# A change to a kernel

A Trainium2 kernel in raw Bass. Each change is traced through the code before it is run; then its result is given, and at the end why.

## The inputs

From the reference program:

~~~python
kernel_name = 'mk_sandwich_d1_jaxref_r4_da72ca'
_drawn_inputs = setup_inputs
def setup_inputs(seed: int=0):
    np.random.seed(seed)
    _w = jnp.asarray
    def _L0_attn_setup():
        import jax, jax.numpy as jnp
        import numpy as np
        DIM = 256
        DIM_HEAD = 64
        HEADS = DIM // DIM_HEAD
        B, N = (2, 512)
        LN_EPS = 1e-05
        RMS_EPS = 1e-08
        def _rmsnorm(x, gamma):
            d = x.shape[-1]
            norm = jnp.linalg.norm(x, axis=-1, keepdims=True) * d ** (-0.5)
            return x / jnp.maximum(norm, RMS_EPS) * gamma
        def _layernorm(x, gamma, beta):
            mu = jnp.mean(x, axis=-1, keepdims=True)
            var = jnp.var(x, axis=-1, keepdims=True)
            return (x - mu) * jax.lax.rsqrt(var + LN_EPS) * gamma + beta
        key = jax.random.key(seed)
        ks = jax.random.split(key, 8)
        s = DIM ** (-0.5)
        return {'x': jax.random.normal(ks[0], (B, N, DIM), dtype=jnp.float32), 'ln_gamma': jnp.ones((DIM,), jnp.float32), 'ln_beta': jnp.zeros((DIM,), jnp.float32), 'q_gamma': jnp.ones((DIM_HEAD,), jnp.float32), 'k_gamma': jnp.ones((DIM_HEAD,), jnp.float32), 'w_q': jax.random.normal(ks[1], (DIM, DIM), jnp.float32) * s, 'w_k': jax.random.normal(ks[2], (DIM, DIM), jnp.float32) * s, 'w_v': jax.random.normal(ks[3], (DIM, DIM), jnp.float32) * s, 'w_o': jax.random.normal(ks[4], (DIM, DIM), jnp.float32) * s, 'b_o': jnp.zeros((DIM,), jnp.float32)}
    _L0_attn_in = _L0_attn_setup()
    def _L0_ffn_setup():
        import jax, jax.numpy as jnp
        import numpy as np
        B, S, H, E = (2, 2048, 256, 8)
        SCALE = 0.5
        key = jax.random.key(seed)
        k1, k2 = jax.random.split(key)
        x = jax.random.normal(k1, (B, S, H), dtype=jnp.float32)
        gate_w = jax.random.normal(k2, (E, H), dtype=jnp.float32) * 0.02
        coeff = SCALE * (1.0 + 0.05 * jnp.arange(E, dtype=jnp.float32))
        expert_w = coeff[:, None, None] * jnp.eye(H, dtype=jnp.float32)
        return {'x': x, 'gate_w': gate_w, 'expert_w': expert_w}
    _L0_ffn_in = _L0_ffn_setup()
    _d = {'L0_attn_x': _L0_attn_in['x'], 'L0_attn_ln_gamma': _L0_attn_in['ln_gamma'], 'L0_attn_ln_beta': _L0_attn_in['ln_beta'], 'L0_attn_q_gamma': _L0_attn_in['q_gamma'], 'L0_attn_k_gamma': _L0_attn_in['k_gamma'], 'L0_attn_w_q': _L0_attn_in['w_q'], 'L0_attn_w_k': _L0_attn_in['w_k'], 'L0_attn_w_v': _L0_attn_in['w_v'], 'L0_attn_w_o': _L0_attn_in['w_o'], 'L0_attn_b_o': _L0_attn_in['b_o'], 'L0_ffn_gate_w': _L0_ffn_in['gate_w'], 'L0_ffn_expert_w': _L0_ffn_in['expert_w']}
    _x0 = _d['L0_attn_x']
    _d['L0_attn_x'] = jax.random.normal(jax.random.fold_in(jax.random.key(seed), 1), (2, 2048, 256), dtype=_x0.dtype)
    del _x0
    return _d
def setup_inputs(seed=0):
    import zlib
    import numpy as np
    out = dict(_drawn_inputs(seed))
    spreads = {'L0_attn_ln_gamma': (1.0, 0.2),
     'L0_attn_ln_beta': (0.0, 0.1),
     'L0_attn_q_gamma': (1.0, 0.2),
     'L0_attn_k_gamma': (1.0, 0.2),
     'L0_attn_b_o': (0.0, 0.1)}
    factors = {}
    for name, (base, spread) in spreads.items():
        noise = np.random.default_rng([zlib.crc32(name.encode()), seed]).standard_normal(out[name].shape)
        drawn = base * np.exp(spread * noise) if base else spread * noise
        out[name] = jnp.asarray(drawn.astype(out[name].dtype))
    for name, factor in factors.items():
        out[name] = (out[name] * factor).astype(out[name].dtype)
    return out
~~~

## The kernel

This version passes the check below. Parts that the changes do not touch are left out, as marked.

~~~python
import math
from contextlib import ExitStack
import concourse.bass as bass
from concourse import mybir
def build(nc, x, wqkvT, woT, weT, wgT, ln_gamma, ln_beta, q_gamma, k_gamma, b_o, out):
    f32, f32r, f16, u32 = mybir.dt.float32, mybir.dt.float32r, mybir.dt.float16, mybir.dt.uint32
    ALU, ACT, AX = mybir.AluOpType, mybir.ActivationFunctionType, mybir.AxisListType
    P = 128
    NB, N, D = x.shape
    DH = q_gamma.shape[0]
    H = D // DH
    KH = D // P
    NE = wgT.shape[1]
    NT = N // P
    TG = 4
    NG = NT // TG
    QB = 1024
    NQB = N // QB
    QT = QB // P
    BANK = 512
    STEPS = NQB * NT
    LAG = 6
    OUT = 2
    NEF, NHI, NLO = 6, 6, 4
    VW = DH + 1 + DH
# ... lines 26 to 28 left out
    KSCALE = 32.0
    QMAX = 512.0
    TOP = 10.5
# ... lines 32 to 35 left out
    PASSES = [(0, 0, 2), (0, 2, 4), (1, 0, 2), (1, 2, 3), (1, 3, 4)]
# ... lines 37 to 39 left out
    NRT, NOT, NU = 8, 6, 4
    DG = D + NE
    NP = NT // 2
    with ExitStack() as ctx:
        def sb(name, shape, dt):
            return ctx.enter_context(nc.sbuf_tensor(name, shape, dt))
# ... lines 46 to 51 left out
        q_T = sb("q_T", [P, H * N], f16)
# ... lines 53 to 56 left out
        e_h, e_l = (sb(n, [P, 4, QB], f16) for n in ("e_h", "e_l"))
# ... lines 58 to 63 left out
        whole = [e_f[:, i, :] for i in range(4)]
        whole += [x_all[:, XT + i * TG:XT + (i + 1) * TG, :].rearrange("p t d -> p (t d)") for i in range(NEF - 4)]
        high = [e_h[:, i, :] for i in range(4)] + [e_x[:, i, :] for i in range(2)]
        low = [e_l[:, i, :] for i in range(NLO)]
# ... lines 68 to 80 left out
        at = 0
# ... lines 82 to 84 left out
        ident = sb("ident", [P, P], f32)
        ident16 = sb("ident16", [P, P], f16)
        ones = sb("ones", [P, P], f32)
# ... lines 88 to 100 left out
        gq = sb("gq", [P, DH], f32)
# ... lines 102 to 108 left out
        ss, nr, nm, rn = (sb(n, [P, 2 * H], f32) for n in ("ss", "nr", "nm", "rn"))
        warm = sb("warm", [P, 1], f32)
        rcol = sb("rcol", [P, 2 * H], f32)
        qn2 = sb("qn2", [P, NT, H], f32)
# ... lines 113 to 119 stand in the diff
        def scratch(at, shape, rows=P):
            n = math.prod(shape)
            a = e_f2[0:rows, at:at + n]
# ... lines 123 to 146 left out
        def bank(i, n=1):
            return banks[:, i * BANK:(i + n) * BANK]
        ps_S = [bank(2 * i, 2) for i in range(3)]
# ... lines 150 to 154 left out
        ps_VG = [bank(4)[:, 0:DG], bank(5)[:, 0:DG]]
        ps_TQ = bank(6).bitcast(f16)[:, 0:H * P]
        ps_TK = bank(7).bitcast(f16)[:, 0:2 * H * P]
        ps_Y = [[bank(2 + i % 2 * 2 + t)[:, 0:DG] for t in range(2)] for i in range(NP)]
        ps_R = bank(6)[:, D:D + MT * NE].rearrange("p (t e) -> p t e", e=NE)
        ps_C = bank(6)[:, D + MT * NE:D + (MT + 1) * NE]
        ps_TX = [bank(i).rearrange("p (k t c) -> p k t c", k=KH, t=2) for i in range(2)]
        ps_U = [bank(2 + i).rearrange("p (t c) -> p t c", t=2) for i in range(NU)]
        ps_T3 = [bank(i).rearrange("p (k t c) -> p k t c", k=KH, t=2) for i in range(2)]
        ps_WT = bank(6).rearrange("p (k n) -> p k n", k=KH)
        ps_BT = bank(7)[:, 0:KH]
        ps_WG = bank(7)[:, 16:16 + KH * NE].rearrange("p (k e) -> p k e", k=KH)
# ... lines 167 to 172 stand in the diff
        raw_wqkv = raw_q[:, 0:KH * 3 * D].rearrange("p (k n) -> p k n", k=KH)
        raw_wo = raw_q[:, KH * 3 * D:KH * 4 * D].rearrange("p (k n) -> p k n", k=KH)
        raw_wg = sb("raw_wg", [P, KH, NE], f32)
        CQ, CESC, CV, CIV = (c_[:, i:i + 1] for i in range(4))
        tmp = [c_[:, i:i + 1] for i in range(4, 16)]
        def sems(names):
            return [sem("s_" + n) for n in names.split()]
        s_x, s_small, s_wq, s_wo, s_we, s_init, s_sc = (sem("s_" + n) for n in "x small wq wo we init sc".split())
        s_rt = [sem(f"s_rt{i}") for i in range(NRT)]
        s_o = [sem(f"s_o{i}") for i in range(NOT)]
        s_cast = [sem(f"s_cast{i}") for i in range(NHI)]
        s_id, s_ones, s_wf, s_qg, s_q2 = sems("id ones wf qg q2")
# ... lines 185 to 191 stand in the diff
        s_E, s_EhA, s_ah, s_y2, s_r1, s_r2, s_xn, s_weh = sems("E EhA ah y2 r1 r2 xn weh")
        s_hh, s_us, s_ur, s_warm = sems("hh us ur warm")
        s_prepP, s_T, s_P, s_T2, s_mxT, s_mxB = sems("prepP T P T2 mxT mxB")
        s_S, s_PV, s_T3, s_Y, s_R, s_TX, s_U, s_WT, s_WG = sems("S PV T3 Y R TX U WT WG")
# ... lines 196 to 198 left out
        def after(eng, signal, count):
            if count > 0:
                eng.wait_ge(signal, count)
# ... lines 202 to 208 left out
        def groups(body):
            for gi in range(NG):
                body(gi, first=gi == 0, last=gi == NG - 1)
        ALL = H * STEPS
        END = 4
        def act_casts(s):
            return s % ALL == ALL - 3 or s % 8 == 7 and s % ALL < ALL - END
        def dve_casts(s):
            return s % ALL >= ALL - END and not act_casts(s)
        def dma_casts(s):
            return not act_casts(s) and not dve_casts(s)
        def casts(by, s):
            return sum(by(i) for i in range(s + 1))
        def slot_casts(s):
            return sum(dma_casts(i) for i in range(s % NHI, s + 1, NHI))
        block = ctx.enter_context(nc.Block())
        @block.sync
        def _(sp):
            sp.dma_start(x_all[:, 0:TG, :], x_d[:, 0:TG, :]).then_inc(s_x, 16)
            sp.dma_start(raw_wqkv, wqkvT.rearrange("(k p) n -> p k n", p=P)).then_inc(s_wq, 16)
            sp.dma_start(raw_wg[:, :, :], wgT.rearrange("(k p) n -> p k n", p=P)).then_inc(s_small, 16)
            for dst, src in ((qg_row, q_gamma), (kg_row, k_gamma)):
                sp.dma_start(dst[:, :], src.partition_broadcast(P)).then_inc(s_small, 16)
            sp.dma_start(bo_row[:, :], b_o.partition_broadcast(2)).then_inc(s_small, 16)
            sp.dma_start(raw_wo, woT.rearrange("(k p) n -> p k n", p=P)).then_inc(s_wo, 16)
            for gi in range(1, NG):
                after(sp, s_x, gi * 16)
                sp.dma_start(x_all[:, gi * TG:(gi + 1) * TG, :], x_d[:, gi * TG:(gi + 1) * TG, :]).then_inc(s_x, 16)
            after(sp, s_tid, TIDS)
            sp.dma_start(rows_d.rearrange("(s p) w -> p s w", p=P).bitcast(u32), spread(absent[:, :], 1, NSL)).then_inc(s_init, 16)
            for b in range(0, NB):
                for i in range(NEF - 4):
                    at = XT + i * TG
                    after(sp, s_El, max(s for s in range((b + 1) * ALL) if s % NEF == 4 + i) + 1)
                    sp.dma_start(x_all[:, at:at + TG, :], x_d[:, b * NT + at:b * NT + at + TG, :]).then_inc(s_xr, 16)
                for gi in range(NG if b + 1 < NB else 0):
                    g = (b + 1) * NG + gi
                    after(sp, s_xn, (g - NG + 1) * TG)
                    after(sp, s_xr, (b + 1) * (NEF - 4) * 16)
                    after(sp, s_x, g * 16)
                    sp.dma_start(x_all[:, gi * TG:(gi + 1) * TG, :], x_d[:, g * TG:(g + 1) * TG, :]).then_inc(s_x, 16)
            after(sp, s_sc, NB * NT * 16)
            for q in range(NPR):
                if q >= NRT:
                    after(sp, s_o[(q - NRT) % NOT], ((q - NRT) // NOT + 1) * 32)
                sp.dma_start(rt[q % NRT], rows_d[q * 2 * P:(q + 1) * 2 * P, :].rearrange("(t p) w -> p t w", p=P)).then_inc(s_rt[q % NRT], 16)
            for i in range(NOT):
                after(sp, s_o[i], len(range(i, NPR, NOT)) * 32)
        @block.gpsimd
        def _(pool):
            for m in (ident, ident16):
                pool.memset(m[:, :], 0.0).then_inc(s_id, 1)
            pool.memset(ones[:, :], 1.0).then_inc(s_ones, 1)
# ... lines 262 to 264 left out
            for i in range(2 * H):
                pool.memset(rcol[:, i:i + 1], 1.0 if i < H else 1.0 / KSCALE).then_inc(s_ones, 1)
            pool.memset(v_mm[:, :, DH:DH + 1], 1.0).then_inc(s_ones, 1)
# ... lines 268 to 290 left out
            def add_identity(w):
# ... lines 292 to 296 left out
                pool.tensor_tensor(diagonal, diagonal, ident[:, :], ALU.add).then_inc(s_wI, 1)
            def low_expert(w):
                e, k = w // KH, w % KH
                half, cols = half_expert(w), slice(e * D, (e + 1) * D)
                after(pool, s_weh, w + 1)
                pool.tensor_tensor(half, half, wmean[:, w:w + 1].to_broadcast([P, D]), ALU.add).then_inc(s_wr, 1)
                after(pool, s_wr, w + 1)
                pool.tensor_tensor(we_l[:, k, cols], half, we_h[:, k, cols].bitcast(f32), ALU.subtract).then_inc(s_wl2, 1)
            after(pool, s_const, 1)
            for b in range(0, NB):
                for gi in range(0, NG):
                    for t in range(TG):
# ... lines 309 to 311 left out
                        after(pool, s_qkn, n + 1)
                        pool.tensor_tensor(qv, qv, spread(gq[:, :], 1, H), ALU.mult).then_inc(s_qg, 1)
                        after(pool, s_qg, n + 1)
                        after(pool, s_qs, n)
                        pool.tensor_tensor(q_sq[:, :], qn, qn, ALU.mult).then_inc(s_q2, 1)
                        if n == 0:
                            after(pool, s_wh, KH + 2)
                            pool.tensor_tensor(wo_l[:, :, 0:D], raw_wo, wo_h[:, :, 0:D].bitcast(f32), ALU.subtract).then_inc(s_wf, 1)
                        if b == 0:
# ... lines 321 to 330 stand in the diff
                        if s < NHI:
                            after(pool, s_init, 16)
                        pool.dma_start(high[s % NHI], whole[s % NEF]).then_inc(s_cast[s % NHI], 16)
                def name_tokens(gi):
                    pool.tensor_copy(x1_all[:, gi * TG:(gi + 1) * TG, D + 2].bitcast(u32), tid[:, (b * NG + gi) * TG:(b * NG + gi + 1) * TG]).then_inc(s_tid, 1)
                def scatter(p):
                    _, ga, gb = PASSES[p]
                    after(pool, s_pg, p * PAGE + PAGE)
                    after(pool, s_xn, (b * NG + gb) * TG)
                    after(pool, s_tid, TIDS + b * NG + gb)
                    after(pool, s_init, 16)
# ... lines 342 to 344 left out
                after(pool, s_S, (b + 1) * ALL)
# ... lines 346 to 356 left out
        def _(act):
# ... lines 358 to 361 left out
            act.activation(warm[:, :], ones[:, 0:1], ACT.Sqrt).then_inc(s_prepA, 1)
# ... lines 363 to 392 left out
            for b in range(0, NB):
                def root(g):
# ... lines 395 to 401 left out
                def squares(n, at, t):
# ... lines 403 to 405 left out
                    act.activation(v_mm[:, at * H:(at + 1) * H, 0:DH], ps_V[t % 2].rearrange("p (h d) -> p h d", h=H),
                                   ACT.Copy, scale=CV).then_inc(s_vh, 1)
                    act.activation(x_gate[:, at, :], ps_VG[t % 2][:, D:], ACT.Copy,
                                   scale=sd[:, n // TG % 2, t:t + 1]).then_inc(s_vh, 1)
                def high_expert(w):
                    e, k = w // KH, w % KH
                    after(act, s_wm, 2 * w + 2)
                    act.activation(we_h[:, k, e * D:(e + 1) * D], raw_we[:, k, e * D:(e + 1) * D], ACT.Identity,
                                   bias=wmean[:, w:w + 1]).then_inc(s_weh, 1)
                def norms(n):
                    after(act, s_ss, n + 1)
                    act.activation(nr[:, :], ss[:, :], ACT.Sqrt, scale=1.0 / DH).then_inc(s_nr, 1)
                def high_qk(n, t):
                    qn, qs = qk_n[t % 2], qk_s[t % 2]
                    after(act, s_qg, n + 1)
                    after(act, s_T2, n - 1)
                    for first, at in ((0, 2 * DH), (H, 0)) if swapped(n % NT) else ((0, 0), (H, 2 * DH)):
                        act.activation(qs[:, first:, at:at + DH], qn[:, first * DH:].rearrange("p (h d) -> p h d", d=DH), ACT.Copy).then_inc(s_hi, 1)
                def move_q(n, at):
                    if n == 0:
                        after(act, s_wf, 2)
                    after(act, s_T2, n + 1)
                    act.activation(q_T[:, :].rearrange("p (h n) -> p h n", h=H)[:, :, at * P:(at + 1) * P],
                                   ps_TQ.rearrange("p (h n) -> p h n", h=H), ACT.Copy).then_inc(s_qe, 1)
                def move_k(n, at):
                    if b:
                        after(act, s_sc, b * NT * 16)
# ... lines 433 to 438 stand in the diff
                        n, at = g * TG + t, gi * TG + t
                        squares(n, at, t)
                        if not (first and t < 1):
                            high_qk(n - 1, t - 1)
                        norms(n)
                        if t == 0 and not last:
                            root(g + 1)
                        if n == 0:
                            transposed_output_weights()
                        if n == 1:
                            gate_of_output()
                        if b == 0 and n >= 2:
# ... lines 451 to 457 stand in the diff
                after(act, s_gs, b * NT)
                root(b * NG)
                if b == 0:
                    prepare()
                high_y(b * NG)
                if b == 0:
                    prepare_bias()
# ... lines 465 to 500 stand in the diff
                def high_attention(i):
                    pr = b * NP + i
                    at = i % 2 * 2 * P
                    after(act, s_T3, pr + 1)
                    after(act, s_Y, pr - 3)
                    act.activation(y_both[i // 2 % 2][0][:, :, at:at + 2 * P].rearrange("p k (t c) -> p k t c", t=2), ps_T3[i % 2], ACT.Copy).then_inc(s_ah, 1)
# ... lines 507 to 512 left out
                def y_root(i):
# ... lines 514 to 516 left out
                    act.activation(sd1[:, i % 2, :], vsum[:, i % 2, :], ACT.Sqrt, bias=eps[:, 0:1], scale=1.0 / D).then_inc(s_r1, 1)
                def x1_root(i):
# ... lines 519 to 521 left out
                    act.activation(dev, dev, ACT.Sqrt, bias=eps[:, 0:1]).then_inc(s_r2, 1)
                def x1_normal(i):
                    pr = b * NP + i
                    after(act, s_k2, 2 * pr + 2)
                    for t in range(2):
                        act.activation(x1_all[:, 2 * i + t, 0:D], x_all[:, 2 * i + t, :], ACT.Identity, bias=shift[:, i % 2, t:t + 1],
                                       scale=r2[:, i % 2, t:t + 1]).then_inc(s_xn, 1)
# ... lines 529 to 566 left out
        def _(dve):
# ... lines 568 to 634 left out
            for b in range(0, NB):
# ... lines 636 to 674 left out
                def low_qk(n, at, t):
# ... lines 676 to 678 left out
                    dve.tensor_tensor(qs[:, :, DH:2 * DH], qk_n[t % 2].rearrange("p (h d) -> p h d", d=DH),
                                      qs[:, :, hi:hi + DH], ALU.subtract).then_inc(s_lo, 1)
                    after(dve, s_q2, n + 1)
                    dve.tensor_reduce(qn2[:, at:at + 1, :].rearrange("p o h -> p (o h)"),
                                      q_sq[:, :].rearrange("p (h d) -> p h d", d=DH), AX.X, ALU.add).then_inc(s_qs, 1)
                def expert_mean(w):
                    e, k = w // KH, w % KH
                    after(dve, s_wI, w + 1)
                    dve.tensor_reduce(wesum[:, w:w + 1], raw_we[:, k, e * D:(e + 1) * D], AX.X, ALU.add).then_inc(s_wm, 1)
                    after(dve, s_wm, 2 * w + 1)
                    dve.tensor_scalar(wmean[:, w:w + 1], wesum[:, w:w + 1], -1.0 / D, None, ALU.mult).then_inc(s_wm, 1)
                def a_dve(gi, first=False, last=False):
                    g = b * NG + gi
                    for t in range(TG):
                        n, at = g * TG + t, gi * TG + t
                        sums(n, at, t)
                        if t == 0 and not last:
# ... lines 696 to 701 left out
                        if not (first and t < 1):
                            low_qk(n - 1, at - 1, t - 1)
                        if t == 0 and not last:
# ... lines 705 to 710 stand in the diff
                    if pb == b - 1 and gb == NG:
                        page(p)
                after(dve, s_Y, b * NP)
# ... lines 714 to 720 left out
                    after(dve, s_ones, 2 + 2 * H + 1)
                groups(a_dve)
                end = b * NT + NT
# ... lines 724 to 741 stand in the diff
                    elif dve_casts(s):
                        after(dve, s_E, s + 1)
                        after(dve, s_PV, s - NHI + 1)
                        dve.tensor_copy(high[s % NHI], whole[s % NEF]).then_inc(s_EhD, 1)
                        after(dve, s_EhD, casts(dve_casts, s))
                    else:
                        after(dve, s_cast[s % NHI], 16 * slot_casts(s))
                    dve.tensor_tensor(low[s % NLO], whole[s % NEF], high[s % NHI], ALU.subtract).then_inc(s_El, 1)
                def move_out(h, qb):
                    unit = (b * H + h) * NQB + qb
                    after(dve, s_PV, unit * NT + NT)
                    if unit == b * H * NQB and b:
                        after(dve, s_sc, b * NT * 16)
                    if unit == 0:
                        after(dve, s_wl2, NE * KH)
                    inverse = rl[:, unit % 2, :].rearrange("p (b q) -> p b q", b=2)
                    dve.reciprocal(inverse, ps_O[:, :, :, DH]).then_inc(s_rl, 1)
                    after(dve, s_rl, unit + 1)
                    for i in range(2):
                        at = qb * QT + i * QT // 2
                        dve.tensor_tensor(attn[:, at:at + QT // 2, h, :], ps_O[:, i, :, 0:DH], spread(inverse[:, i, :], 2, DH), ALU.mult).then_inc(s_Oev, 1)
                def head_dve(b, h):
                    hh = b * H + h
                    for k in range(STEPS):
                        if k % NT == OUT and k >= NT:
                            move_out(h, k // NT - 1)
# ... lines 768 to 773 stand in the diff
                def low_attention(i):
                    pr = b * NP + i
                    at = i % 2 * 2 * P
                    hi, lo = y_both[i // 2 % 2]
                    after(dve, s_ah, pr + 1)
                    dve.tensor_tensor(lo[:, :, at:at + 2 * P].rearrange("p k (t c) -> p k t c", t=2), ps_T3[i % 2],
                                      hi[:, :, at:at + 2 * P].rearrange("p k (t c) -> p k t c", t=2).bitcast(f32), ALU.subtract).then_inc(s_al, 1)
                def residual(i):
                    pr = b * NP + i
                    after(dve, s_r1, pr + 1)
                    dve.reciprocal(rs1[:, i % 2, :], sd1[:, i % 2, :]).then_inc(s_k1, 1)
# ... lines 785 to 787 left out
                    for t in range(2):
                        dve.scalar_tensor_tensor(out=x_all[:, 2 * i + t, :], in0=ps_Y[i][t][:, 0:D],
                                                 scalar=rs1[:, i % 2, t:t + 1], in1=x_all[:, 2 * i + t, :], op0=ALU.mult, op1=ALU.add).then_inc(s_x1, 1)
                def gate_scores(i):
                    at = 2 * i - max(ga for pb, ga, gb in PASSES if pb == b and ga <= i // 2) * TG
                    for t in range(2):
                        dve.scalar_tensor_tensor(out=gs[:, at + t, :], in0=ps_Y[i][t][:, D:], scalar=rs1[:, i % 2, t:t + 1],
                                                 in1=x_gate[:, 2 * i + t, :], op0=ALU.mult, op1=ALU.add).then_inc(s_gs, 1)
# ... lines 796 to 894 left out
            last = len(PASSES)
# ... lines 896 to 928 left out
        def _(pe):
            def products(dst, terms):
                n = len(terms)
                for i, (l, r) in enumerate(terms):
                    ins = pe.matmul(dst, l, r, start=(i == 0), stop=(i == n - 1))
# ... lines 934 to 940 left out
            def bias_rows():
                after(pe, s_wq, 16)
                for c0, c1 in ((0, 2 * D), (2 * D, 3 * D)):
                    ins = products(ps_BQ[:, c0:c1], [(spread(bet[:, k], 1, 2), raw_wqkv[:, k, c0:c1]) for k in range(KH)])
                ins.then_inc(s_bq, 1)
            def transposed_output_weights():
# ... lines 947 to 952 left out
                for n in range(KH):
                    ins = pe.matmul(ps_BT[:, n:n + 1], boc[0:1, n * P:(n + 1) * P], ones[0:1, 0:1], start=True, stop=True)
                ins.then_inc(s_WT, 1)
            def gate_of_output():
# ... lines 957 to 959 left out
                ins = products(ps_BG, [(spread(bo_T[:, n], 1, 2), raw_wg[:, n, :]) for n in range(KH)])
                ins.then_inc(s_WG, 1)
            def transpose_group(g, done):
                for k in range(KH):
                    for t in range(TG):
                        ins = pe.transpose(ps_T[:, k, t * P:(t + 1) * P], xhat[:, t, k * P:(k + 1) * P], ident[:, :])
# ... lines 966 to 980 left out
            def transpose_qk(n, t):
                qs = qk_s[t % 2]
                after(pe, s_lo, n + 1)
                after(pe, s_pg, (sum(pb < b for pb, _, _ in PASSES) - 1) * PAGE + 2)
                after(pe, s_qe, n)
                after(pe, s_ke, n)
                for h in range(H):
                    at = DH * swapped(n % NT)
                    pe.transpose(ps_TQ[:, h * P:(h + 1) * P], qs[:, h, at:at + 2 * DH], ident16[:, :])
                for h in range(H):
                    for a in range(2):
                        ins = pe.transpose(ps_TK[:, (2 * h + a) * P:(2 * h + a + 1) * P],
                                           qs[:, H + h, a * DH:(a + 2) * DH], ident16[:, :])
                ins.then_inc(s_T2, 1)
            for b in range(0, NB):
# ... lines 996 to 999 left out
                def a_pe(gi, first=False, last=False):
                    g = b * NG + gi
                    for t in range(TG):
                        n = g * TG + t
                        if t < TG - 1 or not last:
# ... lines 1005 to 1007 left out
                        if n == 0:
                            gate_of_output()
                        if t == 1 and not last:
# ... lines 1011 to 1018 stand in the diff
                    after(pe, s_id, 7)
                group_T(b * NG)
                after(pe, s_gs, b * NT)
# ... lines 1022 to 1025 left out
                    after(pe, s_ws, KH)
                    after(pe, s_wf, 1)
                after(pe, s_ys, b * NG + 1)
                project(b * NT, 0)
# ... lines 1030 to 1046 stand in the diff
                                after(pe, s_E, s - 2)
                            for c in range(QB // BANK):
                                rows = slice(0, P) if cross else slice(c * DH, (c + 1) * DH)
                                at = h * N + qb * QB + c * BANK
                                ins = pe.matmul(ps_S[s % ALL % 3][:, c * BANK:(c + 1) * BANK],
                                                k_T[rows, 1 - c if cross else c, h * N + j * P:h * N + (j + 1) * P],
                                                q_T[rows, at:at + BANK], start=cross, stop=not cross, skip_group_check=True)
                            if not cross:
                                ins.then_inc(s_S, 1)
                def pv(hh, h, k):
                    s = hh * STEPS + k
                    j, unit = k % NT, hh * NQB + k // NT
                    after(pe, s_El, s + 1)
                    v = v_mm[:, j * H + h, :]
                    for q in range(QT):
                        first = j == 0 and q % (QT // 2) == 0
                        if first:
                            after(pe, s_Oev, 2 * unit - 1 + q // (QT // 2))
                        o = ps_O[:, q // (QT // 2), q % (QT // 2), :]
                        at = slice(q * P, (q + 1) * P)
                        pe.matmul(o, high[s % NHI][:, at], v[:, 0:DH + 1], start=first, stop=False, skip_group_check=True)
                        pe.matmul(o[:, 0:DH], high[s % NHI][:, at], v[:, DH + 1:VW], start=False, stop=False, skip_group_check=True)
                        ins = pe.matmul(o, low[s % NLO][:, at], v[:, 0:DH + 1], start=False, stop=j == NT - 1, skip_group_check=True)
# ... lines 1070 to 1082 stand in the diff
                after(pe, s_wl, 3)
                after(pe, s_wf, 2)
                def attention_T(i):
                    after(pe, s_Oev, 2 * ((b * H + H) * NQB - (2 if 2 * i < QT else 1)) + 2 * i % QT // (QT // 2) + 1)
                    after(pe, s_al, b * NP + i - 1)
                    for k in range(KH):
                        for t in range(2):
                            ins = pe.transpose(ps_T3[i % 2][:, k, t, :], heads_out[:, 2 * i + t, k * P:(k + 1) * P], ident[:, :])
                    ins.then_inc(s_T3, 1)
                def project_attention(i):
                    after(pe, s_al, b * NP + i + 1)
                    after(pe, s_gs, 2 * (b * NP + i - 1))
                    for t in range(2):
                        ins = products(ps_Y[i][t], three(i % 2 * 2 + t, wo_h, wo_l, 0, DG, *y_both[i // 2 % 2]) + [(ones2[:, :], bo2[:, :])])
                    ins.then_inc(s_Y, 1)
                def ranks(p):
# ... lines 1099 to 1104 left out
                    for t in range(nt):
                        for later in range(t + 1, nt):
                            pe.matmul(ps_R[:, later, :], ones16[:, :], hot[:, t, :], start=False, stop=False, skip_group_check=True)
                        ins = pe.matmul(ps_C, ones16[:, :], hot[:, t, :], start=False, stop=t == nt - 1, skip_group_check=True)
# ... lines 1109 to 1129 left out
            def rows_T(q):
                after(pe, s_rt[q % NRT], (q // NRT + 1) * 16)
                after(pe, s_hl, q - 1)
                for k in range(KH):
                    for t in range(2):
                        ins = pe.transpose(ps_TX[q % 2][:, k, t, :], rt[q % NRT][:, t, k * P:(k + 1) * P], ident[:, :])
# ... lines 1136 to 1176 left out
~~~

## The check

Each version is built for the chip and then run in the instruction-level simulator with its race detector on. The run must end, and the outputs must be finite and agree with the reference within bounds. A version can fail by a data race, a semaphore race, a deadlock, NaN or inf, wrong values, a read of memory that it has not written, or a refusal by the build. The simulator fills memory that was never written with NaN and refuses most reads of bytes that still belong to an earlier tile.

## Change 1, to the kernel above

~~~diff
--- before.py
+++ after.py
@@ -113,7 +113,8 @@
         qmx = sb("qmx", [P, H], f32)
         qmT = sb("qmT", [H, 1], f32)
         qmD = sb("qmD", [H, H], f32)
-        nbias = sb("nbias", [P, H], f32)
+        top, root2, quot = (sb(n, [P, H], f32) for n in ("top", "root2", "quot"))
+        nbias = sb("nbias", [P, NQB, H], f32)
         rl = sb("rl", [P, 2, QT], f32)
         e_f2 = e_f32[:, 2 * QB:]
         dump = [e_f32[:, QB + i * D:QB + (i + 1) * D] for i in range(4)]
@@ -167,6 +168,8 @@
         ps_BG = bank(7)[0:2, 64:64 + NE]
         ps_BQ = bank(6, 2)[0:2, 0:3 * D]
         ps_sum = bank(4)[:, 0:3]
+        ps_mT = [bank(i)[0:H, 2 * P:3 * P] for i in (0, 6)]
+        ps_mB = [bank(i)[:, 3 * P:3 * P + H] for i in (0, 6)]
         ps_gm = bank(5)[:, 0:NE]
         raw_we = attn[:, :, :, :].rearrange("p t h d -> p (t h d)").rearrange("p (k n) -> p k n", k=KH)
         raw_q = q_T[:, :].bitcast(f32)
@@ -185,7 +188,7 @@
         s_xr, s_tid, s_wI, s_wr, s_wl2 = sems("xr tid wI wr wl2")
         s_prep, s_const, s_ws, s_woc, s_wgc, s_bc, s_wm, s_b2, s_bq, s_wl = sems("prep const ws woc wgc bc wm b2 bq wl")
         s_dve, s_dq, s_eps, s_xh, s_ys, s_ss, s_qkn, s_lo, s_vl, s_qe, s_qs, s_mxD, s_nb = sems("dve dq eps xh ys ss qkn lo vl qe qs mxD nb")
-        s_EhD, s_El, s_Oev = sems("EhD El Oev")
+        s_EhD, s_El, s_Oev, s_root = sems("EhD El Oev root")
         s_rl, s_al, s_k1, s_x1, s_b1, s_k2, s_base, s_gs, s_hot, s_pg, s_tab = sems("rl al k1 x1 b1 k2 base gs hot pg tab")
         s_hl, s_uk, s_fin = sems("hl uk fin")
         s_prepA, s_wh, s_bh, s_wt, s_sd, s_yh, s_sq, s_vh, s_nr, s_hi, s_ke, s_mx = sems("prepA wh bh wt sd yh sq vh nr hi ke mx")
@@ -321,10 +324,13 @@
                             add_identity(n)
                         if b == 0 and n >= 3:
                             low_expert(n - 3)
-                if b == 0:
-                    for w in range(NT - 3, NT):
-                        low_expert(w)
                 for s in range(b * ALL, (b + 1) * ALL):
+                    if 8 <= s < 11:
+                        low_expert(NT - 11 + s)
+                    if s == b * ALL + 2:
+                        after(pool, s_T2, b * NT + NT - 1)
+                    if s == b * ALL + 3:
+                        after(pool, s_qs, b * NT + NT)
                     if dma_casts(s):
                         after(pool, s_E, s + 1)
                         after(pool, s_PV, s - NHI + 1)
@@ -433,6 +439,9 @@
                     after(act, s_T2, n + 1)
                     act.activation(k_T[:, :, :].rearrange("p a (h n) -> p h a n", h=H)[:, :, :, at * P:(at + 1) * P],
                                    ps_TK.rearrange("p (h a n) -> p h a n", h=H, a=2), ACT.Copy).then_inc(s_ke, 1)
+                def root_of_largest():
+                    after(act, s_mxB, b * NQB + 1)
+                    act.activation(top[:, :], ps_mB[0], ACT.Sqrt).then_inc(s_mx, 1)
                 def a_act(gi, first=False, last=False):
                     g = b * NG + gi
                     for t in range(TG):
@@ -451,7 +460,9 @@
                             high_expert(n - 2)
                         if t == 2 and not last:
                             high_y(g + 1)
-                        if not (first and t < 2):
+                        if t == 2 and last:
+                            root_of_largest()
+                        if not (first and t < 2) and at < NT - 1:
                             move_k(n - 2, at - 2)
                             move_q(n - 2, at - 2)
                 after(act, s_Y, b * NP)
@@ -465,36 +476,37 @@
                     after(act, s_const, 1)
                 groups(a_act)
                 end = b * NT + NT
-                high_qk(end - 1, NT - 1)
-                for t in range(NT - 2, NT):
-                    move_k(b * NT + t, t)
-                    move_q(b * NT + t, t)
-                if b == 0:
-                    for w in range(NT - 2, NT):
-                        high_expert(w)
-                after(act, s_mxB, b + 1)
-                act.activation(nm[:, 0:H], bank(0)[:, 0:H], ACT.Sqrt).then_inc(s_mx, 1)
-                after(act, s_warm, 2 * b)
-                act.activation(warm[:, :], ones[:, 0:1], ACT.Exp).then_inc(s_warm, 1)
-                after(act, s_nb, 2 * b + 2)
                 def exp_step(hh, h, k):
                     s = hh * STEPS + k
+                    if s == b * ALL + 1:
+                        after(act, s_ss, end)
+                    if s == b * ALL or s == b * ALL + NT:
+                        after(act, s_nb, 2 * (b * NQB + k // NT) + 2)
                     after(act, s_S, s + 1)
                     after(act, s_El, s - NEF + 1)
-                    act.activation(whole[s % NEF], ps_S[s % ALL % 3], ACT.Exp, bias=bias_of(h), scale=CESC).then_inc(s_E, 1)
+                    act.activation(whole[s % NEF], ps_S[s % ALL % 3], ACT.Exp, bias=bias_of(h, k // NT), scale=CESC).then_inc(s_E, 1)
                     j = s - 1
                     if j >= b * ALL and act_casts(j):
                         after(act, s_PV, j - NHI + 1)
                         after(act, s_E, j + 1)
-                        if j < NHI:
-                            after(act, s_init, 16)
                         act.activation(high[j % NHI], whole[j % NEF], ACT.Copy).then_inc(s_EhA, 1)
-                def bias_of(h):
-                    return nbias[:, h:h + 1]
+                def bias_of(h, qb):
+                    return nbias[:, qb, h:h + 1]
                 def head_act(b, h):
                     hh = b * H + h
                     for k in range(STEPS):
                         exp_step(hh, h, k)
+                        if h == 0 and k == 0:
+                            move_k(end - 3, NT - 3)
+                            move_q(end - 3, NT - 3)
+                            high_qk(end - 1, NT - 1)
+                            move_k(end - 2, NT - 2)
+                        if h == 0 and k == 1:
+                            move_k(end - 1, NT - 1)
+                        if b == 0 and h == 0 and k in (6, 7):
+                            high_expert(NT - 8 + k)
+                after(act, s_warm, 2 * b)
+                act.activation(warm[:, :], ones[:, 0:1], ACT.Exp).then_inc(s_warm, 1)
                 head_act(b, 0)
                 for h in range(1, H):
                     head_act(b, h)
@@ -705,6 +717,53 @@
                             group_normal(g + 1, gi + 1)
                         if t == 2 and not last:
                             low_y(g + 1)
+                        if last and t == 0:
+                            largest(0)
+                        if last and t == 1:
+                            largest_diagonal(0)
+                        if last and t == 3:
+                            bias(0)
+                def largest(qb):
+                    c, half = b * NQB + qb, QT * (qb + 1)
+                    after(dve, s_qs, b * NT + half)
+                    dve.tensor_reduce(qmx[:, :], qn2[:, half - QT:half, :].rearrange("p t h -> p h t"), AX.X, ALU.max).then_inc(s_mxD, 1)
+                def largest_diagonal(qb):
+                    c = b * NQB + qb
+                    after(dve, s_mxT, c + 1)
+                    dve.tensor_reduce(qmT[:, :], ps_mT[qb], AX.X, ALU.max).then_inc(s_mxD, 1)
+                    after(dve, s_mxD, 3 * c + 2)
+                    dve.tensor_scalar(qmD[:, :], ident[0:H, 0:H], qmT[:, 0:1], None, ALU.mult).then_inc(s_mxD, 1)
+                def largest_out(qb):
+                    c = b * NQB + qb
+                    after(dve, s_mxB, c + 1)
+                    dve.tensor_copy(top[:, :], ps_mB[qb]).then_inc(s_root, 1)
+                def root_of_largest(qb):
+                    after(dve, s_root, 9 * b + 1)
+                    dve.tensor_scalar(root2[:, :].bitcast(u32), top[:, :].bitcast(u32), 0.5, 532487680.0, ALU.mult, ALU.add).then_inc(s_root, 1)
+                    for i in range(2):
+                        after(dve, s_root, 9 * b + 2 + 4 * i)
+                        dve.reciprocal(quot[:, :], root2[:, :]).then_inc(s_root, 1)
+                        after(dve, s_root, 9 * b + 3 + 4 * i)
+                        dve.tensor_tensor(quot[:, :], quot[:, :], top[:, :], ALU.mult).then_inc(s_root, 1)
+                        after(dve, s_root, 9 * b + 4 + 4 * i)
+                        dve.tensor_tensor(root2[:, :], root2[:, :], quot[:, :], ALU.add).then_inc(s_root, 1)
+                        if i == 0:
+                            after(dve, s_root, 9 * b + 5)
+                            dve.tensor_scalar(root2[:, :], root2[:, :], 0.5, None, ALU.mult).then_inc(s_root, 1)
+                def bias(qb):
+                    c = b * NQB + qb
+                    if qb == 0:
+                        after(dve, s_mx, b + 1)
+                        dve.tensor_scalar(nbias[:, 0, :], top[:, :], -KSCALE * math.sqrt(DH), None, ALU.mult).then_inc(s_nb, 1)
+                    else:
+                        after(dve, s_root, 9 * b + 9)
+                        dve.tensor_scalar(nbias[:, 1, :], root2[:, :], -KSCALE * math.sqrt(DH) / 2, None, ALU.mult).then_inc(s_nb, 1)
+                    after(dve, s_nb, 2 * c + 1)
+                    dve.tensor_scalar(nbias[:, qb, :], nbias[:, qb, :], CESC, TOP, ALU.mult, ALU.add).then_inc(s_nb, 1)
+                def move_q(n, at):
+                    after(dve, s_T2, n + 1)
+                    dve.tensor_copy(q_T[:, :].rearrange("p (h n) -> p h n", h=H)[:, :, at * P:(at + 1) * P],
+                                    ps_TQ.rearrange("p (h n) -> p h n", h=H)).then_inc(s_qe, 1)
                 group_stats(b * NG, 0)
                 group_normal(b * NG, 0)
                 for p, (pb, ga, gb) in enumerate(PASSES):
@@ -724,18 +783,15 @@
                 low_qk(end - 1, NT - 1, NT - 1)
                 if b == 0:
                     expert_mean(NT - 1)
-                after(dve, s_qs, b * NT + NT)
-                dve.tensor_reduce(qmx[:, :], qn2[:, :, :].rearrange("p t h -> p h t"), AX.X, ALU.max).then_inc(s_mxD, 1)
-                after(dve, s_mxT, b + 1)
-                dve.tensor_reduce(qmT[:, :], bank(0)[0:H, 0:P], AX.X, ALU.max).then_inc(s_mxD, 1)
-                after(dve, s_mxD, 3 * b + 2)
-                dve.tensor_scalar(qmD[:, :], ident[0:H, 0:H], qmT[:, 0:1], None, ALU.mult).then_inc(s_mxD, 1)
-                after(dve, s_mx, b + 1)
-                dve.tensor_scalar(nbias[:, :], nm[:, 0:H], CESC, None, ALU.mult).then_inc(s_nb, 1)
-                after(dve, s_nb, 2 * b + 1)
-                dve.tensor_scalar(nbias[:, :], nbias[:, :], -KSCALE * math.sqrt(DH), TOP, ALU.mult, ALU.add).then_inc(s_nb, 1)
+                move_q(end - 2, NT - 2)
+                largest(1)
                 def parts(hh, h, k):
                     s = hh * STEPS + k
+                    if s < b * ALL + 2:
+                        after(dve, s_q2, end - 1 + k)
+                        after(dve, s_hi, 2 * (end - 1 + k))
+                    if s == b * ALL + 2:
+                        after(dve, s_T2, end)
                     after(dve, s_PV, s - NLO + 1)
                     if act_casts(s):
                         after(dve, s_EhA, casts(act_casts, s))
@@ -768,6 +824,13 @@
                         if k == OUT and h:
                             move_out(h - 1, NQB - 1)
                         parts(hh, h, k)
+                        if h == 0 and k == 0:
+                            move_q(end - 1, NT - 1)
+                            largest_diagonal(1)
+                            largest_out(1)
+                        if h == 0 and k == 4:
+                            root_of_largest(1)
+                            bias(1)
                 head_dve(b, 0)
                 for h in range(1, H):
                     head_dve(b, h)
@@ -1011,8 +1074,20 @@
                             group_T(g + 1)
                         if n == 1:
                             after(pe, s_wl, 2)
-                        if not (first and t < 1):
+                        if last and t == 1:
+                            largest_T(0)
+                        if last and t == 2:
+                            largest_everywhere(0)
+                        if not (first and t < 1) and not (last and t == TG - 1):
                             transpose_qk(n - 1, t - 1)
+                def largest_T(qb):
+                    c = b * NQB + qb
+                    after(pe, s_mxD, 3 * c + 1)
+                    pe.transpose(ps_mT[qb], qmx[:, :], ident[:, :]).then_inc(s_mxT, 1)
+                def largest_everywhere(qb):
+                    c = b * NQB + qb
+                    after(pe, s_mxD, 3 * c + 3)
+                    pe.matmul(ps_mB[qb], ones[0:H, :], qmD[:, :], start=True, stop=True).then_inc(s_mxB, 1)
                 after(pe, s_E, b * H * STEPS)
                 if b == 0:
                     prepare()
@@ -1030,17 +1105,10 @@
                 if b == 0:
                     transposed_output_weights()
                 groups(a_pe)
-                transpose_qk(b * NT + NT - 1, NT - 1)
-                after(pe, s_mxD, 3 * b + 1)
-                pe.transpose(bank(0)[0:H, 0:P], qmx[:, :], ident[:, :]).then_inc(s_mxT, 1)
-                after(pe, s_mxD, 3 * b + 3)
-                pe.matmul(bank(0)[:, 0:H], ones[0:H, :], qmD[:, :], start=True, stop=True).then_inc(s_mxB, 1)
-                after(pe, s_mx, b + 1)
-                after(pe, s_ke, b * NT + NT)
-                after(pe, s_qe, b * NT + NT)
-                def scores(hh, h, k):
+                end = b * NT + NT
+                def scores(hh, h, *ks):
                     for part in ("cross", "high"):
-                        for s in (hh * STEPS + k, hh * STEPS + k + 1):
+                        for s in [hh * STEPS + k for k in ks]:
                             qb, j = s % STEPS // NT, s % NT
                             cross = part == "cross"
                             if cross:
@@ -1070,13 +1138,34 @@
                     ins.then_inc(s_PV, 1)
                 def head_pe(b, h):
                     hh = b * H + h
-                    for k in range(0, STEPS, 2):
-                        scores(hh, h, k)
+                    for k in range(0 if h else LAG, STEPS, 2):
+                        scores(hh, h, k, k + 1)
                         for i in (k - LAG, k - LAG + 1):
-                            if i >= 0:
+                            if i >= 2 or i >= 0 and h:
                                 pv(hh, h, i)
                             elif h:
                                 pv(hh - 1, h - 1, STEPS + i)
+                hh = b * H
+                after(pe, s_ke, end - 3)
+                after(pe, s_qe, end - 3)
+                after(pe, s_nb, 2 * b * NQB + 2)
+                scores(hh, 0, 0)
+                after(pe, s_qkn, end)
+                scores(hh, 0, 1)
+                transpose_qk(end - 2, NT - 2)
+                after(pe, s_vl, end)
+                after(pe, s_vh, 2 * end)
+                scores(hh, 0, 2)
+                transpose_qk(end - 1, NT - 1)
+                scores(hh, 0, 3)
+                after(pe, s_qe, end)
+                largest_T(1)
+                scores(hh, 0, 4, 5)
+                largest_everywhere(1)
+                after(pe, s_ke, end)
+                after(pe, s_root, 9 * b + 1)
+                pv(hh, 0, 0)
+                pv(hh, 0, 1)
                 head_pe(b, 0)
                 for h in range(1, H):
                     head_pe(b, h)
~~~

### Trace

1. Hunks in order.
- Buffers: `top, root2, quot` are [128,4] f32 and `nbias` is [128,2,4], about 64 more bytes per partition.
- PSUM views: `ps_mT` is columns 256:384 and `ps_mB` columns 384:388 of bank 0 (qb 0) and bank 6 (qb 1).
- One new semaphore, `s_root`.
- Pool: `low_expert(13..15)` moves to s=8..10, with waits at s=2 and s=3.
- Act: `root_of_largest` in the last group at t=2; the moves of tiles 13..15 are spread into `exp_step` 0 and 1; bias per query block; the `s_init` wait goes; `high_expert(14,15)` at k=6,7.
- DVE: two-part maximum, Newton root, `bias(qb)`, `move_q` for tiles 14 and 15, new waits in `parts`.
- PE: `largest_T`/`largest_everywhere` twice per batch; first scores interleaved with the last transposes; `head_pe` for h=0 starts at k=6.

2. Constants: NT=16, QT=8, NQB=2, STEPS=32, ALL=128, NHI=NEF=6, NLO=4. Growth is small.

3. `s_mxD`: `largest` adds 1 and `largest_diagonal` adds 2, so 3 per c. Batch 0 gives 1,2,3, then 4,5,6; PE waits 3c+1 (1, 4) and 3c+3 (3, 6), DVE waits 3c+2 (2, 5). `s_nb`: two per c, and Act waits 4b+2 at k=0 and 4b+4 at k=16. `s_root`: copy 1, guess 2, then 3,4,5,6 with the halving, then 7,8,9; the waits 9b+2..5, then 9b+6..8, then 9b+9 match.

4. Last group of batch 0. DVE t=0: `largest(0)` needs `s_qs` 8, already 12. PE t=1: `largest_T(0)` needs that. DVE t=1: the diagonal. PE t=2: `largest_everywhere(0)`, then `transpose_qk(13)`. Could Act's root at n=14 block the PE it waits on? It waits for `s_mxB` 1, which PE issues before `transpose_qk(13)`; the `s_ke`/`s_qe` 13 which that transpose needs come from Act's move of tile 12, after the root. `norms(14)` also precedes the root, so DVE's `s_lo` 14 can arrive. `bias(0)` at DVE t=3 waits `s_mx` 1. No cycle.

5. Is bank 0 free then? The last transpose group is issued at gi=2, t=1, and its readers finish with `s_ys`, which PE waits for before projecting group 3. The line placing `ps_T` is left out. DVE reads mT before `s_mxD` 3 lets PE write mB; Act reads mB before `s_nb` 2 lets `scores(0)` write banks 0-1. Closed as far as printed.

6. Handover, batch 0, end=16. PE: `s_ke`, `s_qe` 13 (tiles 0..12), `s_nb` 2, scores 0. Act: exp 0, moves of tile 13, `high_qk(15)`, then `move_k(14)` waiting for T2 15. PE: `s_qkn` 16, scores 1, `transpose_qk(14)` needing `s_lo` 15, `s_ke` 14, `s_qe` 14: given by Act's tile 13. DVE: `low_qk(15)` waits for Act's `s_hi`, then `move_q(14)` waits T2 15. PE: scores 2, `transpose_qk(15)` needing `s_lo` 16, `s_qe` 15 and `s_ke` 15, all available. Act: exp 1, then `move_k(15)` on T2 16. DVE: `parts(0)` needs the cast of slot 0, which Pool issues on `s_E` 1; then `move_q(15)`.

7. PE goes on: scores 3 (`s_E` 1), `s_qe` 16, `largest_T(1)`, scores 4 and 5 (`s_E` 2 and 3). Could exp 2 wait on DVE, which is held in `largest_diagonal(1)` or `largest_out(1)`? Exp 2 needs only `s_S` 3; its `s_El` count is negative. So PE reaches `largest_everywhere(1)`, DVE copies, `s_root` 1 comes, and `pv(0)`, `pv(1)` proceed after `s_El` 1, 2. In batch 1 exp 130 needs `s_El` 125 of batch 0, long met. No deadlock.

8. `s_qe` now has two incrementing engines. Can Act's increment for tile 13 and DVE's for tile 14 swap? DVE's waits T2 15, which follows a PE wait on `s_qe` 14, so Act's comes first. Tile 15 follows tile 14 on DVE. Batch 1's Act moves wait on transposes whose PE waits cover 16. Ordered.

9. Bank 6: `ps_TQ` is 512 f16, columns 0:256, disjoint from mT and mB. DVE's read of tile 15 ends before `largest_T(1)` (`s_qe` end). DVE's mT read ends before mB is written (`s_mxD` 6), and its mB read before `pv(0)` (`s_root` 9b+1). Bank 7 holds `ps_TK`; `s_ke` end precedes `pv(0)`. `ps_O`'s definition is left out; if it is banks 6 and 7, these waits cover both. Act on bank 7 beside DVE on bank 6 is no collision.

10. Banks 2-5: `scores(1)` waits `s_qkn` 16, which follows the squares through ss and nr; `scores(2)` waits `s_vl` 16 and `s_vh` 32, where Act adds two per tile. Score slots after that use `s_E` s-2.

11. Scratch aliases. `sq` lies in whole[1]; exp 1 waits `s_ss` end. Where `qk_n`, `qk_s` and `q_sq` lie is left out, but sizes fit the waits: `qk_n` 2 KiB each beside low[0], low[1] (`s_q2`, `s_hi` 15 or 16 tiles); `qk_s` 3 KiB each and `q_sq` 1 KiB beside high[2..3] and low[2..3] (T2 15 on Pool, `s_qs` 16, T2 16 on DVE). Tile 14 uses parity 0 and tile 15 parity 1, agreeing with these counts. Against PE's own earlier reads, exp 0 and exp 2 rest on PE order after the projections; the Trainium skill's TensorE page says matmuls complete in program order.

12. Does losing `s_init` on Act matter? `act_casts(j)` for j<6 is false (first is 7), so it was dead. Pool keeps its wait.

13. Experts: Pool s=8,9,10 gives w=13,14,15. `high_expert(13)` is at n=15, 14 and 15 at k=6,7, with `s_wm` 32 from `expert_mean(15)` before DVE's `parts`. `move_out` of unit 0 at k=18 waits `s_wl2` 16. The raw weights in `attn` survive until then.

14. `head_pe` h=0 starts at k=6 with i=0,1 skipped (already done), k=8 gives 2,3, ending at 25; h=1, k=0 takes 26,27. Every product occurs once.

15. Reads: scores 0..5 read q tiles 0..7 and k tiles 0..5, all below 13; the later moves write disjoint columns. `top` is rewritten by DVE after its own bias(0) read, and by Act in batch 1 only after Act waited `s_nb` 4. `qmD` is rewritten for qb 1 after `s_mx`, which follows `s_mxB`, and for batch 1's qb 0 after DVE's own wait on `s_mxB` in `largest_out(1)`; `qmx` after `s_mxT`.

16. Values: the bit guess `bits/2 + 532487680` is within a few percent; one Newton step gives under 1e-3, the second near fp32. The last halving is in `-KSCALE*sqrt(DH)/2`. Bias equals -K·sqrt(DH)·root·CESC + TOP as before. A per-block bound stays a bound for its queries, and softmax cancels it within a query. The u32 `tensor_scalar` with fp32 immediates is arithmetic in FP32 per the Trainium skill's VectorE page, and values near 1e9 fit u32; rounding there only perturbs the guess. The same source and destination dtype is legal, and each PSUM input is the only one of its instruction.

17. No fault found. The riskiest access is `pv(0)` overwriting bank 6 beside DVE's late copy, closed by `after(pe, s_root, 9 * b + 1)`; next is the early exp into scratch, partly hidden. The version is expected to pass.

Verdict before the run: it passes the check (chance of passing: 85 in 100).

### Result

The version failed with a data race.

~~~text
RaceCondition: Single-core race (core 0)
READ(e_h) without proper synchronization with prior op WRITE(e_h) that updates s_cast2 to 352, but this READ only waited on s_cast2 >= 336. The prior op is SDMA packets on SWDGE queue 0 (qPoolDynamic) engines 0,1,2,3,4,5,6,7,8,9,10,11,12,13,14,15 (#125 on engine 0).
Prior Instruction I-814 :  PL DMACopy wait:S[s_PV]>=123 out=[dt.float16@e_h_set+2048:[[4096, 128], [1, 1024]]] in=[dt.float32@e_f_set+2048:[[4096, 128], [1, 1024]]] queue=qPoolDynamic mode=Copy oob_is_err=True cce_op=AluOpType.bypass single_packet=False ant_dge_precooked=False  update:S[s_cast2]+=16
Current Instruction I-11089 :  PE Matmult wait:S[s_ke]>=30 out=[dt.float16@banks_set+6144:[[8192, 128], [1, 128]]] in=[dt.float16@ident16_set:[[128, 128], [1, 128]], dt.float16@e_h_set+2112:[[4096, 128], [1, 128]]] start_tensor_calc=True stop_tensor_calc=True is_transpose=True tile_size=(128, 128) tile_position=(0, 0) 
~~~

## Trying a fix

The message pairs two uses of `e_h` slot 2. I-814 is Pool's cast DMA; its `s_PV>=123` is `s - NHI + 1`, so s=128, and 128 % 6 = 2. Slot 2 receives its 22nd DMA cast there: 22*16 = 352. I-11089 is the PE's `transpose_qk(30)`, waiting `s_ke>=30` and reading element 2112 of `e_h`, inside that slot. The added waits stand at `b * ALL + 2` and `b * ALL + 3`, which reach slots 2 and 3 only in batch 0. Since ALL is no multiple of NHI, batch 1 writes these slots at s=128 and 129, before the waits at 130 and 131. Step 11 assumed batch 0's slots. The repair must place each wait before its slot's first cast in either batch. The `s_qs` wait, likely for `q_sq` in slot 3, has the same slip. `NLO` divides ALL, so DVE's waits stay aligned; `sq` in whole[1] is met later, at s=133.

~~~diff
--- before.py
+++ after.py
@@ -328,7 +328,7 @@
                     if 8 <= s < 11:
                         low_expert(NT - 11 + s)
-                    if s == b * ALL + 2:
+                    if s == b * ALL + (2 - b * ALL) % NHI:
                         after(pool, s_T2, b * NT + NT - 1)
-                    if s == b * ALL + 3:
+                    if s == b * ALL + (3 - b * ALL) % NHI:
                         after(pool, s_qs, b * NT + NT)
                     if dma_casts(s):
~~~

Batch 0 keeps its waits at s=2 and 3; batch 1 now takes them at 128 and 129. Transpose 30 needs exp 128 and Act's moves of tile 29, but no cast of batch 1, and `s_qs` 32 comes before DVE's first `parts`, so no cycle arises. The remaining risk is the same slot shift in `whole`: exp 128 writes slot 2, where `e_f2` scratch starts, and its users are partly in left-out lines. Slots 4 and 5 of `high` are likewise met two steps earlier. Chance of passing: 77 in 100.

The patched version passed the check.

The run confirms that no race is left in either batch under the simulator; the patched version was not run on a chip. The patch cures the fault: both waits now come at their slots' first cast. In batch 1 the casts at s=128 and 129 now wait for transpose 30, since `s_T2` 31 counts it; transpose 31 is not in that count and may still run beside them. No run tested the `s_qs` line alone, and `q_sq` in slot 3 is a guess at left-out lines.

## Why change 1 failed

A wait that guards an aliased buffer must stand before the first write to that buffer. The place of that write follows from the code's slot arithmetic, `high[s % NHI]` with a step counted over both batches, and not from the step within a batch.

Before the change PE issued `transpose_qk(b * NT + NT - 1, NT - 1)` and waited `s_ke` and `s_qe` for all tiles before any `scores`. No cast of the batch could then precede a transpose, whatever its slot.

A chip could be harmed: the engines run independently and the cast's DMA can land before the transpose reads, giving wrong q or k. Not run.

The trace in hindsight. Step 11 went wrong. It paired the waits with slots ("`qk_s` 3 KiB each ... beside high[2..3]", "T2 15 on Pool"), which holds only for batch 0. The tile counts and parities in it are right; the steps at which Pool waits are not. Step 2 had listed 128 and 6, and step 6 replayed only batch 0's handover. Computing 128 % 6 beside `s == b * ALL + 2` would have shown the miss.

What step 11 says of exp 0 and exp 2 was also argued only with batch 0's slots. Exp 128 writes `whole[2]`, where `e_f2` begins, and exp 129 writes `whole[3]`. What the scratch holds there is left out, but the patched version passed with these slots unchanged, so the simulator found no race on them.

Step 17's "No fault found" was false. Its ranking named the bank 6 overwrite and the early exp into scratch, but not Pool's casts into `high`, where the race was.

To carry over. When a change guards scratch aliases by a step number within a batch while slots are indexed by the global step, compute the steps per batch modulo each ring length and replay the handover for each later batch.
